# Pairwise bilinear embedding interactions feeding a three-layer perceptron

A Trainium2 kernel in raw Bass, and a series of changes to it. Each change is traced through the code, then its result is given.

The kernel works through four chunks of 512 batch rows. Pool gathers embedding rows into a ten-slot ring, the PE transposes them, and the Scalar and Vector engines split them into high and low parts in `p` while `q` keeps the full value; weights get the same split, granule by granule, through five slots. For 200 pairs of tiles per chunk, the PE multiplies into three PSUM slots, the Vector engine multiplies the result by `q` into the `product` ring, and the PE sums over partitions into `z_ps`, which the Scalar engine copies to `z` block by block. Three dense layers then run on the PE and Scalar engine. Counting semaphores order the engines, several of them started with an amount of free slots such as `FREE_X` and `FREE_P`.

## The inputs

The reference program's inputs, by name, type and shape:

~~~text
dense_ctx: float32 [2048, 16]
ids: int32 [2048, 40]
tbl_0: float32 [12500, 64]
tbl_1: float32 [1000, 64]
tbl_2: float32 [1250, 64]
tbl_3: float32 [1000, 64]
tbl_4: float32 [12500, 64]
tbl_5: float32 [12500, 64]
tbl_6: float32 [1250, 64]
tbl_7: float32 [1250, 64]
tbl_8: float32 [12500, 64]
tbl_9: float32 [1250, 64]
tbl_10: float32 [125000, 64]
tbl_11: float32 [125000, 64]
tbl_12: float32 [1000, 64]
tbl_13: float32 [12500, 64]
tbl_14: float32 [1250, 64]
tbl_15: float32 [12500, 64]
tbl_16: float32 [12500, 64]
tbl_17: float32 [12500, 64]
tbl_18: float32 [1000, 64]
tbl_19: float32 [12500, 64]
tbl_20: float32 [1250, 64]
tbl_21: float32 [12500, 64]
tbl_22: float32 [1250, 64]
tbl_23: float32 [1000, 64]
tbl_24: float32 [1000, 64]
tbl_25: float32 [12500, 64]
tbl_26: float32 [12500, 64]
tbl_27: float32 [12500, 64]
tbl_28: float32 [1000, 64]
tbl_29: float32 [1250, 64]
tbl_30: float32 [1000, 64]
tbl_31: float32 [1250, 64]
tbl_32: float32 [1000, 64]
tbl_33: float32 [12500, 64]
tbl_34: float32 [1250, 64]
tbl_35: float32 [1000, 64]
tbl_36: float32 [12500, 64]
tbl_37: float32 [1250, 64]
tbl_38: float32 [1250, 64]
tbl_39: float32 [1250, 64]
W_top1: float32 [796, 512]
b_top1: float32 [512]
W_top2: float32 [512, 256]
b_top2: float32 [256]
W_top3: float32 [256, 1]
L0_rec_param: float32 [64, 780, 64]
~~~

## The kernel

This version passes the check below.

~~~python
import numpy as np
import concourse.bass as bass
import concourse.mybir as mybir
FIELDS, E, BATCH, DENSE = 40, 64, 2048, 16
H1, H2 = 512, 256
P = 128
B = 512
CHUNKS = BATCH // B
ROWT = B // P
KP = FIELDS // 2
TILES = [(k, i) for k in range(KP) for i in range(2 * k + 1)]
NT = len(TILES)
NP = NT // 2
WT = 4
NW = NT // WT
ZT = 64
NZ = -(-NT // ZT)
LAST_ROWS_FREE = 8
G_SLOTS, Q_SLOTS, W_SLOTS, T_SLOTS, R_SLOTS = 10, 4, 5, 3, 4
W_ON_VECTOR = (1, 3)
W_ON_POOL = tuple(s for s in range(W_SLOTS) if s not in W_ON_VECTOR)
RED_LAG = 2
def pair_index(i, j):
    return i * FIELDS - i * (i + 1) // 2 + j - i - 1
def z_row(t, half):
    block, u = divmod(t, ZT)
    return block * P + 32 * (u % 4) + 2 * (u // 4) + half
EARLY_K = 4
EARLY_W = 4
def prep_at(k):
    return (k * k - 12) // 2
def low_at(k):
    return min(prep_at(k) + 1, k * k // 2)
def build(nc, dense_t, ids, tables, w_tiles, w1, b1, w2, b2, w3, y):
    from contextlib import ExitStack
    f32, f32r, i32 = mybir.dt.float32, mybir.dt.float32r, mybir.dt.int32
    ALU, ACT = mybir.AluOpType, mybir.ActivationFunctionType
    with ExitStack() as ctx:
        def sb(name, shape, dt=f32):
            return ctx.enter_context(nc.sbuf_tensor(name, shape, dt))
        def sem(name):
            return ctx.enter_context(nc.semaphore(name))
        ids_all = sb("ids_all", [P, BATCH // P, FIELDS], i32)
        ids_early = sb("ids_early", [P, ROWT, FIELDS // 2], i32)
        ids_late = sb("ids_late", [P, ROWT, FIELDS // 2], i32)
        rows = sb("rows", [P, G_SLOTS, ROWT, 2 * E])
        ident = sb("ident", [P, 8 + P])
        ones = sb("ones", [P, 62])
        q = sb("q", [P, Q_SLOTS, B])
        p = sb("p", [P, FIELDS - 1, B], f32r)
        w_raw = sb("w_raw", [P, W_SLOTS, WT * P])
        w_hi = sb("w_hi", [P, W_SLOTS, WT * P], f32r)
        w_lo = sb("w_lo", [P, W_SLOTS, WT * P], f32r)
        product = sb("product", [P, R_SLOTS, 2, B])
        z = sb("z", [P, NZ, B])
        dense_sb = sb("dense_sb", [DENSE, B])
        w1_sb = sb("w1_sb", [P, NZ, H1])
        w2_sb = sb("w2_sb", [P, H1 // P, H2])
        w3_sb = sb("w3_sb", [P, H2 // P])
        b1_sb = sb("b1_sb", [P, H1 // P])
        b2_sb = sb("b2_sb", [P, H2 // P])
        h1 = sb("h1", [P, H1 // P, B])
        h2 = z[:, 0:H2 // P, :]
        y_sb = sb("y_sb", [1, BATCH])
        t_ps = ctx.enter_context(nc.psum_tensor("t_ps", [P, T_SLOTS, 2, B], f32))
        z_ps = ctx.enter_context(nc.psum_tensor("z_ps", [P, B], f32))
        x_ps = ctx.enter_context(nc.psum_tensor("x_ps", [P, B], f32))
        ids_in = sem("ids_in")
        layers_in = sem("layers_in")
        dense_in = sem("dense_in")
        y_out = sem("y_out")
        ident_ready = sem("ident_ready")
        ones_ready = sem("ones_ready")
        ids_ready = sem("ids_ready")
        lookups_begun = sem("lookups_begun")
        raw_in = [sem(f"raw_in{s}") for s in range(W_SLOTS)]
        rows_in = [sem(f"rows_in{s}") for s in range(G_SLOTS)]
        x_ready = sem("x_ready")
        lo_vector = sem("lo_vector")
        lo_pool = sem("lo_pool")
        FREE_X, FREE_V, FREE_P, FREE_L = G_SLOTS, len(W_ON_VECTOR), len(W_ON_POOL), 2
        e_hi = sem("e_hi")
        e_ready = sem("e_ready")
        hi_ready = sem("hi_ready")
        t_ready = sem("t_ready")
        product_ready = sem("product_ready")
        summed = sem("summed")
        z_ready = sem("z_ready")
        layer_ps = sem("layer_ps")
        layer_sb = sem("layer_sb")
        PIECES = H1 // P + H2 // P + 1
        block = ctx.enter_context(nc.Block())
        def lo_of(g):
            turn, s = divmod(g, W_SLOTS)
            if s in W_ON_VECTOR:
                return lo_vector, len(W_ON_VECTOR) * KW, len(W_ON_VECTOR) * turn + W_ON_VECTOR.index(s), FREE_V
            return lo_pool, len(W_ON_POOL) * KW, len(W_ON_POOL) * turn + W_ON_POOL.index(s), FREE_P
        def layer_bank(piece):
            return t_ps[:, piece // 2 % T_SLOTS, piece % 2, :]
        KW = NW // W_SLOTS
        @block.sync
        def _(sp):
            sp.dma_start(ids_all[:], ids.rearrange("(t p) f -> p t f", p=P)).then_inc(ids_in, 16)
            def load_granules(c, j):
                for s in range(W_SLOTS):
                    free, _, n, _ = lo_of(s)
                    per_turn = len(W_ON_VECTOR) if s in W_ON_VECTOR else len(W_ON_POOL)
                    sp.wait_ge(free, c * (per_turn * KW) + j * per_turn + (n + 1))
                    col = j * (W_SLOTS * WT * P) + s * WT * P
                    for half in range(2):
                        sp.dma_start(w_raw[64 * half:64 * half + 64, s, :], w_tiles[:, bass.ds(col, WT * P)])\
                          .then_inc(raw_in[s], 16)
            load_granules(0, 0)
            sp.dma_start(w1_sb[:], w1).then_inc(layers_in, 16)
            sp.dma_start(b1_sb[:], b1).then_inc(layers_in, 16)
            sp.dma_start(w2_sb[:], w2).then_inc(layers_in, 16)
            sp.dma_start(b2_sb[:], b2).then_inc(layers_in, 16)
            sp.dma_start(w3_sb[:], w3).then_inc(layers_in, 16)
            with sp.Fori(1, KW) as j:
                load_granules(0, j)
            with sp.Fori(1, CHUNKS) as c:
                with sp.Fori(0, KW) as j:
                    load_granules(c, j)
        @block.gpsimd
        def _(pool):
            def copy_ids(c, late, nth):
                dst = ids_late if late else ids_early
                src = ids_all[:, bass.ds(c * ROWT, ROWT), (FIELDS // 2) * late:(FIELDS // 2) * (late + 1)]
                nc.gpsimd.tensor_copy(dst[:], src).then_inc(ids_ready, 1)
                pool.wait_ge(ids_ready, nth)
                pool.sem_inc(lookups_begun, 1)
            def lookup(c, k, m):
                t, h = divmod(m, 2)
                if m == 0:
                    pool.wait_ge(x_ready, c * KP + (k + 1))
                    pool.sem_inc(lookups_begun, 1)
                late, col = divmod(2 * k + h, FIELDS // 2)
                idx = (ids_late if late else ids_early)[:, t, col:col + 1]
                nc.gpsimd.indirect_dma_start(
                    rows[:, k % G_SLOTS, t, h * E:(h + 1) * E], None, tables[2 * k + h],
                    bass.IndirectOffsetOnAxis(idx, axis=0)).then_inc(rows_in[k % G_SLOTS], 16)
            def low_weights(c, g):
                s = g % W_SLOTS
                pool.wait_ge(hi_ready, c * NW + (g + 1))
                nc.gpsimd.tensor_tensor(w_lo[:, s, :], w_raw[:, s, :], w_hi[:, s, :].bitcast(f32),
                                        ALU.subtract).then_inc(lo_pool, 1)
            def chunk(c, first, last):
                for n in range(NP):
                    if n == 0 and not first:
                        copy_ids(c, 1, c * 2 + 2)
                    if n == NP // 2 and not last:
                        copy_ids(c + 1, 0, c * 2 + 3)
                    for k in range(KP):
                        for m in range(2 * ROWT):
                            if k >= KP // 2 or first:
                                at = (k - KP // 2) * 10 + m if not first else min(max(0, (k * k - 12) // 2 - 12), 9 * k)
                                if at == n:
                                    lookup(c, k, m)
                            if k < KP // 2 and not last and NP // 2 + 10 * k + m == n:
                                lookup(c + 1, k, m)
                    for g in range(NW):
                        if g % W_SLOTS in W_ON_POOL and max(0, 2 * g - 5) == n:
                            low_weights(c, g)
            pool.wait_ge(ids_in, 16)
            copy_ids(0, 0, 1)
            copy_ids(0, 1, 2)
            pool.sem_inc(lo_pool, FREE_P)
            nc.gpsimd.memset(ident[:], 0.0).then_inc(ident_ready, 1)
            pool.wait_ge(ident_ready, 1)
            nc.gpsimd.affine_select(out=ident[:], in_=ident[:], compare_op=ALU.not_equal, fill=1.0, base=8,
                                    pattern=[[-1, 8 + P]], channel_multiplier=1).then_inc(ident_ready, 1)
            pool.wait_ge(ident_ready, 2)
            chunk(0, True, False)
            with pool.Fori(1, CHUNKS - 1) as c:
                chunk(c, False, False)
            chunk(CHUNKS - 1, False, True)
        @block.scalar
        def _(act):
            def high_parts(c, k):
                act.wait_ge(x_ready, c * KP + (FREE_X + k + 1))
                if k >= Q_SLOTS:
                    act.wait_ge(product_ready, c * NP + (k - Q_SLOTS + 1) ** 2 // 2 + 1)
                x = x_ps[:, :]
                nc.scalar.copy(p[0:64, 2 * k, :], x[0:64, :])
                if 2 * k + 1 < FIELDS - 1:
                    nc.scalar.copy(p[64:128, 2 * k + 1, :], x[64:128, :])
                nc.scalar.copy(q[:, k % Q_SLOTS, :], x).then_inc(e_hi, 1)
            def high_weights(c, g):
                s = g % W_SLOTS
                if g >= W_SLOTS:
                    act.wait_ge(t_ready, c * NP + 2 * (g - W_SLOTS) + 2)
                act.wait_ge(raw_in[s], c * (32 * KW) + 32 * (g // W_SLOTS + 1))
                nc.scalar.copy(w_hi[:, s, :], w_raw[:, s, :]).then_inc(hi_ready, 1)
            def keep_z(c, block_):
                act.wait_ge(summed, c * NP + min((block_ + 1) * ZT // 2, NP))
                nc.scalar.copy(z[:, block_, :], z_ps[:, :]).then_inc(z_ready, 1)
            def chunk(c, last):
                act.dma_start(dense_sb[:], dense_t[:, bass.ds(c * B, B)]).then_inc(dense_in, 16)
                for n in range(NP):
                    for k in range(EARLY_K, KP):
                        if prep_at(k) == n:
                            high_parts(c, k)
                    for g in range(EARLY_W, NW):
                        if max(0, 2 * g - 6) == n:
                            high_weights(c, g)
                    for blk in range(NZ - 1):
                        if (blk + 1) * ZT // 2 + RED_LAG == n:
                            keep_z(c, blk)
                keep_z(c, NZ - 1)
                if not last:
                    for g in range(EARLY_W):
                        high_weights(c + 1, g)
                act.wait_ge(layers_in, 80)
                for m in range(H1 // P):
                    if not last:
                        high_parts(c + 1, m)
                    act.wait_ge(layer_ps, c * PIECES + (m + 1))
                    nc.scalar.activation(h1[:, m, :], layer_bank(m), ACT.Relu, bias=b1_sb[:, m:m + 1])\
                      .then_inc(layer_sb, 1)
                for m in range(H2 // P):
                    act.wait_ge(layer_ps, c * PIECES + (H1 // P + m + 1))
                    nc.scalar.activation(h2[:, m, :], layer_bank(H1 // P + m), ACT.Relu, bias=b2_sb[:, m:m + 1])\
                      .then_inc(layer_sb, 1)
                act.wait_ge(layer_ps, c * PIECES + PIECES)
                nc.scalar.copy(y_sb[:, bass.ds(c * B, B)], layer_bank(PIECES - 1)[0:1, :]).then_inc(layer_sb, 1)
            act.sem_inc(layer_sb, FREE_L)
            for g in range(EARLY_W):
                high_weights(0, g)
            for k in range(EARLY_K):
                high_parts(0, k)
            with act.Fori(0, CHUNKS - 1) as c:
                chunk(c, False)
            chunk(CHUNKS - 1, True)
            act.wait_ge(layer_sb, CHUNKS * PIECES + FREE_L)
            act.dma_start(y, y_sb[:]).then_inc(y_out, 16)
            act.wait_ge(y_out, 16)
        @block.vector
        def _(dve):
            def low_parts(c, k):
                dve.wait_ge(e_hi, c * KP + (k + 1))
                x = x_ps[:, :]
                last = nc.vector.tensor_tensor(p[64:128, 2 * k, :], x[0:64, :], p[0:64, 2 * k, :].bitcast(f32),
                                               ALU.subtract)
                if 2 * k + 1 < FIELDS - 1:
                    last = nc.vector.tensor_tensor(p[0:64, 2 * k + 1, :], x[64:128, :],
                                                   p[64:128, 2 * k + 1, :].bitcast(f32), ALU.subtract)
                last.then_inc(e_ready, 1)
            def low_weights(c, g):
                s = g % W_SLOTS
                dve.wait_ge(hi_ready, c * NW + (g + 1))
                nc.vector.tensor_tensor(w_lo[:, s, :], w_raw[:, s, :], w_hi[:, s, :].bitcast(f32),
                                        ALU.subtract).then_inc(lo_vector, 1)
            def products(c, n):
                k0, k1 = TILES[2 * n][0], TILES[2 * n + 1][0]
                if n >= R_SLOTS:
                    dve.wait_ge(summed, c * NP + (n - R_SLOTS + 1))
                dve.wait_ge(t_ready, c * NP + (n + 1))
                out, t = product[:, n % R_SLOTS, :, :], t_ps[:, n % T_SLOTS, :, :]
                if k0 == k1:
                    both = q[:, k0 % Q_SLOTS:k0 % Q_SLOTS + 1, :].to_broadcast([P, 2, B])
                    nc.vector.tensor_tensor(out, t, both, ALU.mult).then_inc(product_ready, 1)
                else:
                    nc.vector.tensor_tensor(out[:, 0, :], t[:, 0, :], q[:, k0 % Q_SLOTS, :], ALU.mult)
                    nc.vector.tensor_tensor(out[:, 1, :], t[:, 1, :], q[:, k1 % Q_SLOTS, :], ALU.mult)\
                      .then_inc(product_ready, 1)
            dve.sem_inc(lo_vector, FREE_V)
            nc.vector.memset(ones[:], 0.0).then_inc(ones_ready, 1)
            dve.wait_ge(ones_ready, 1)
            nc.vector.memset(ones[0:64, 30:31], 1.0).then_inc(ones_ready, 1)
            nc.vector.memset(ones[64:128, 31:32], 1.0).then_inc(ones_ready, 1)
            def chunk(c, last):
                for n in range(NP):
                    for k in range(EARLY_K, KP):
                        if low_at(k) == n:
                            low_parts(c, k)
                    for g in range(NW):
                        if g % W_SLOTS in W_ON_VECTOR and max(0, 2 * g - 5) == n:
                            low_weights(c, g)
                    products(c, n)
                if not last:
                    for k in range(EARLY_K):
                        low_parts(c + 1, k)
            for k in range(EARLY_K):
                low_parts(0, k)
            with dve.Fori(0, CHUNKS - 1) as c:
                chunk(c, False)
            chunk(CHUNKS - 1, True)
        @block.tensor
        def _(pe):
            def transpose_rows(c, k):
                if k >= 1:
                    pe.wait_ge(e_ready, c * KP + k)
                pe.wait_ge(rows_in[k % G_SLOTS],
                           c * (KP // G_SLOTS * 128) + 128 * (k // G_SLOTS + 1))
                for t in range(ROWT):
                    last = nc.tensor.transpose(x_ps[:, t * P:(t + 1) * P],
                                               rows[:, k % G_SLOTS, t, :], ident[:, 8:8 + P])
                last.then_inc(x_ready, 1)
            def multiply(c, n):
                g = 2 * n // WT
                if 2 * n % WT == 0:
                    done, per_chunk, nth, start = lo_of(g)
                    pe.wait_ge(done, c * per_chunk + (start + nth + 1))
                if n >= T_SLOTS:
                    pe.wait_ge(product_ready, c * NP + (n - T_SLOTS + 1))
                for h in range(2):
                    k, i = TILES[2 * n + h]
                    if i == 0:
                        pe.wait_ge(e_ready, c * KP + (k + 1))
                    w = slice((2 * n + h) % WT * P, ((2 * n + h) % WT + 1) * P)
                    nc.tensor.matmul(t_ps[:, n % T_SLOTS, h, :], w_lo[:, g % W_SLOTS, w], p[:, i, :],
                                     start=True, stop=False)
                    last = nc.tensor.matmul(t_ps[:, n % T_SLOTS, h, :], w_hi[:, g % W_SLOTS, w], p[:, i, :],
                                            start=False, stop=True)
                last.then_inc(t_ready, 1)
            def sum_features(c, n):
                if 2 * n == (NZ - 1) * ZT:
                    pe.wait_ge(dense_in, c * 16 + 16)
                pe.wait_ge(product_ready, c * NP + (n + 1))
                for h in range(2):
                    blk, u = divmod(2 * n + h, ZT)
                    group, s = u % 4, u // 4
                    if u == 0 and blk >= 1:
                        pe.wait_ge(z_ready, c * NZ + blk)
                    last_of_group = min(ZT, NT - blk * ZT) // 4 - 1
                    last = nc.tensor.matmul(z_ps[32 * group:32 * group + 32, :],
                                            ones[:, 30 - 2 * s:62 - 2 * s], product[:, n % R_SLOTS, h, :],
                                            start=(s == 0), stop=(s == last_of_group))
                    if blk == NZ - 1 and u == 0:
                        nc.tensor.matmul(z_ps[0:32, :], ident[0:DENSE, 0:32], dense_sb[:, :],
                                         start=False, stop=False)
                last.then_inc(summed, 1)
            def layer(c, first_piece, pieces, weights, x, kt, early):
                for m in range(pieces):
                    piece = first_piece + m
                    if early:
                        transpose_rows(c + 1, m)
                    for j in range(kt):
                        last = nc.tensor.matmul(layer_bank(piece), weights[:, j, m * P:(m + 1) * P],
                                                x[:, j, :], start=(j == 0), stop=(j == kt - 1))
                    last.then_inc(layer_ps, 1)
            pe.sem_inc(x_ready, FREE_X)
            pe.wait_ge(ident_ready, 2)
            pe.wait_ge(ones_ready, 3)
            def chunk(c, last):
                pe.wait_ge(layer_sb, c * PIECES + FREE_L)
                for n in range(NP):
                    for k in range(EARLY_K, KP):
                        if prep_at(k) == n:
                            transpose_rows(c, k)
                    multiply(c, n)
                    if n % 2 and n > RED_LAG:
                        sum_features(c, n - RED_LAG - 1)
                        sum_features(c, n - RED_LAG)
                for n in range(NP - RED_LAG, NP):
                    sum_features(c, n)
                pe.wait_ge(layers_in, 80)
                pe.wait_ge(z_ready, c * NZ + NZ)
                layer(c, 0, H1 // P, w1_sb, z, NZ, not last)
                pe.wait_ge(layer_sb, c * PIECES + (FREE_L + H1 // P))
                layer(c, H1 // P, H2 // P, w2_sb, h1, H1 // P, False)
                pe.wait_ge(layer_sb, c * PIECES + (FREE_L + PIECES - 1))
                for j in range(H2 // P):
                    mm = nc.tensor.matmul(layer_bank(PIECES - 1)[0:1, :], w3_sb[:, j:j + 1], h2[:, j, :],
                                          start=(j == 0), stop=(j == H2 // P - 1))
                mm.then_inc(layer_ps, 1)
            for k in range(EARLY_K):
                transpose_rows(0, k)
            with pe.Fori(0, CHUNKS - 1) as c:
                chunk(c, False)
            chunk(CHUNKS - 1, True)
def kernel(**inputs):
    import concourse.bacc as bacc
    from concourse.bass_utils import run_bass_kernel_spmd
    a = {n: np.asarray(v) for n, v in inputs.items()}
    param = a["L0_rec_param"]
    w_tiles = np.zeros((E, NT, 2, E), param.dtype)
    w1 = np.zeros((NZ * P, H1), a["W_top1"].dtype)
    for t, (k, i) in enumerate(TILES):
        for half in range(2):
            if i < 2 * k + half:
                w_tiles[:, t, half] = param[:, pair_index(i, 2 * k + half)].T
                w1[z_row(t, half)] = a["W_top1"][pair_index(i, 2 * k + half)]
    at = (NZ - 1) * P + LAST_ROWS_FREE
    w1[at:at + DENSE] = a["W_top1"][FIELDS * (FIELDS - 1) // 2:]
    def by_partition(x):
        return np.ascontiguousarray(x.reshape(-1, P, x.shape[-1]).transpose(1, 0, 2))
    arrays = {
        "dense_t": np.ascontiguousarray(a["dense_ctx"].T),
        "ids": np.ascontiguousarray(a["ids"]),
        "w_tiles": w_tiles.reshape(E, NT * P),
        "w1": by_partition(w1),
        "b1": np.ascontiguousarray(a["b_top1"].reshape(-1, P).T),
        "w2": by_partition(a["W_top2"]),
        "b2": np.ascontiguousarray(a["b_top2"].reshape(-1, P).T),
        "w3": np.ascontiguousarray(a["W_top3"].reshape(-1, P).T),
    }
    for f in range(FIELDS):
        arrays[f"tbl_{f}"] = np.ascontiguousarray(a[f"tbl_{f}"])
    nc = bacc.Bacc("TRN2", target_bir_lowering=False, num_devices=1)
    d = {n: nc.dram_tensor(n, v.shape, mybir.dt.from_np(v.dtype), kind="ExternalInput").ap()
         for n, v in arrays.items()}
    y = nc.dram_tensor("y", (1, BATCH), mybir.dt.float32, kind="ExternalOutput").ap()
    build(nc, d["dense_t"], d["ids"], [d[f"tbl_{f}"] for f in range(FIELDS)], d["w_tiles"],
          d["w1"], d["b1"], d["w2"], d["b2"], d["w3"], y)
    r = run_bass_kernel_spmd(nc, [arrays], core_ids=[0])
    return r.results[0]["y"].reshape(BATCH, 1)
~~~

## The check

Each version is built for the chip and then run in the instruction-level simulator with its race detector on. The run must end, and the outputs must be finite and agree with the reference within bounds. A version can fail by a data race (a PSUM bank conflict among them), a semaphore race, a deadlock, NaN or inf, wrong values, a read of memory that it has not written, or a refusal by the build. The simulator fills memory that was never written with NaN and refuses most reads of bytes that still belong to an earlier tile.

## Change 1, to the kernel above

~~~diff
--- before.py
+++ after.py
@@ -16,10 +16,10 @@
 ZT = 64
 NZ = -(-NT // ZT)
 LAST_ROWS_FREE = 8
-G_SLOTS, Q_SLOTS, W_SLOTS, T_SLOTS, R_SLOTS = 10, 4, 5, 3, 4
+G_SLOTS, Q_SLOTS, W_SLOTS, T_SLOTS, R_SLOTS = 10, 4, 5, 3, 6
 W_ON_VECTOR = (1, 3)
 W_ON_POOL = tuple(s for s in range(W_SLOTS) if s not in W_ON_VECTOR)
-RED_LAG = 2
+SUMS = 4
 def pair_index(i, j):
     return i * FIELDS - i * (i + 1) // 2 + j - i - 1
 def z_row(t, half):
@@ -53,15 +53,15 @@
         w_lo = sb("w_lo", [P, W_SLOTS, WT * P], f32r)
         product = sb("product", [P, R_SLOTS, 2, B])
         z = sb("z", [P, NZ, B])
+        h1 = product[:, 0:H1 // P // 2, :, :].rearrange("p s h b -> p (s h) b")
         dense_sb = sb("dense_sb", [DENSE, B])
         w1_sb = sb("w1_sb", [P, NZ, H1])
         w2_sb = sb("w2_sb", [P, H1 // P, H2])
         w3_sb = sb("w3_sb", [P, H2 // P])
         b1_sb = sb("b1_sb", [P, H1 // P])
         b2_sb = sb("b2_sb", [P, H2 // P])
-        h1 = sb("h1", [P, H1 // P, B])
         h2 = z[:, 0:H2 // P, :]
-        y_sb = sb("y_sb", [1, BATCH])
+        y_sb = sb("y_sb", [1, B])
         t_ps = ctx.enter_context(nc.psum_tensor("t_ps", [P, T_SLOTS, 2, B], f32))
         z_ps = ctx.enter_context(nc.psum_tensor("z_ps", [P, B], f32))
         x_ps = ctx.enter_context(nc.psum_tensor("x_ps", [P, B], f32))
@@ -204,7 +204,7 @@
                         if max(0, 2 * g - 6) == n:
                             high_weights(c, g)
                     for blk in range(NZ - 1):
-                        if (blk + 1) * ZT // 2 + RED_LAG == n:
+                        if (blk + 1) * ZT // 2 + 1 == n:
                             keep_z(c, blk)
                 keep_z(c, NZ - 1)
                 if not last:
@@ -222,7 +222,10 @@
                     nc.scalar.activation(h2[:, m, :], layer_bank(H1 // P + m), ACT.Relu, bias=b2_sb[:, m:m + 1])\
                       .then_inc(layer_sb, 1)
                 act.wait_ge(layer_ps, c * PIECES + PIECES)
-                nc.scalar.copy(y_sb[:, bass.ds(c * B, B)], layer_bank(PIECES - 1)[0:1, :]).then_inc(layer_sb, 1)
+                nc.scalar.copy(y_sb[:], layer_bank(PIECES - 1)[0:1, :]).then_inc(layer_sb, 1)
+                act.wait_ge(layer_sb, c * PIECES + (FREE_L + PIECES))
+                act.dma_start(y[:, bass.ds(c * B, B)], y_sb[:]).then_inc(y_out, 16)
+                act.wait_ge(y_out, c * 16 + 16)
             act.sem_inc(layer_sb, FREE_L)
             for g in range(EARLY_W):
                 high_weights(0, g)
@@ -231,9 +234,6 @@
             with act.Fori(0, CHUNKS - 1) as c:
                 chunk(c, False)
             chunk(CHUNKS - 1, True)
-            act.wait_ge(layer_sb, CHUNKS * PIECES + FREE_L)
-            act.dma_start(y, y_sb[:]).then_inc(y_out, 16)
-            act.wait_ge(y_out, 16)
         @block.vector
         def _(dve):
             def low_parts(c, k):
@@ -349,10 +349,10 @@
                         if prep_at(k) == n:
                             transpose_rows(c, k)
                     multiply(c, n)
-                    if n % 2 and n > RED_LAG:
-                        sum_features(c, n - RED_LAG - 1)
-                        sum_features(c, n - RED_LAG)
-                for n in range(NP - RED_LAG, NP):
+                    if n % SUMS == 0 and n > 0:
+                        for s in range(n - SUMS, n):
+                            sum_features(c, s)
+                for n in range(NP - SUMS, NP):
                     sum_features(c, n)
                 pe.wait_ge(layers_in, 80)
                 pe.wait_ge(z_ready, c * NZ + NZ)
~~~

The change lays `h1` over the first two slots of a six-slot `product` ring, sums features four pairs at a time, and shrinks `y_sb` to one chunk, stored at each chunk's end. Two things are to be checked: whether every access to `product` and `h1` in their shared bytes is ordered across the chunk boundary, and whether the `summed`, `product_ready` and `z_ready` waits always let `sum_features`, `products` and `keep_z` proceed.

`h1` covers `product` slots 0 and 1, last filled in a chunk by pairs 198 and 199. `sum_features` reads them ahead of the layer matmuls, and the Trainium skill's TensorE page says matmuls complete in program order. So `act.wait_ge(layer_ps, c * PIECES + (m + 1))` puts every ring read before the `h1` write. The second layer reads `h1` after its `layer_sb` wait. In the next chunk pairs 0 to 5 skip the `summed` wait, yet each waits on `t_ready` from a multiply behind those reads. The shared bytes are ordered on both sides.

Groups at n = 4, 8, …, 196 sum pairs 0 to 195, and the tail sums 196 to 199. `multiply` at n needs products through n - 3, hence `summed` at n - 8, and at least n - 4 sums precede it. A group's last product, n - 1, needs n - 6; n - 4 are done. `keep_z` for block b stands at 32(b+1) + 1 and needs 32(b+1) sums, issued after multiply 32(b+1). The sum that waits on `z_ready` follows multiply 32(b+1) + 4. Every wait is met.

Verdict: it passes the check.

Result: the version passed the check.

## Change 2, on top of change 1

~~~diff
--- before.py
+++ after.py
@@ -17,9 +17,10 @@
 NZ = -(-NT // ZT)
 LAST_ROWS_FREE = 8
 G_SLOTS, Q_SLOTS, W_SLOTS, T_SLOTS, R_SLOTS = 10, 4, 5, 3, 6
-W_ON_VECTOR = (1, 3)
+W_ON_VECTOR = (3,)
 W_ON_POOL = tuple(s for s in range(W_SLOTS) if s not in W_ON_VECTOR)
 SUMS = 4
+LAG = 1
 def pair_index(i, j):
     return i * FIELDS - i * (i + 1) // 2 + j - i - 1
 def z_row(t, half):
@@ -144,6 +145,10 @@
                 pool.wait_ge(hi_ready, c * NW + (g + 1))
                 nc.gpsimd.tensor_tensor(w_lo[:, s, :], w_raw[:, s, :], w_hi[:, s, :].bitcast(f32),
                                         ALU.subtract).then_inc(lo_pool, 1)
+            def lookup_at(k, m, first):
+                if first:
+                    return 0 if k < 4 else min(max(k * k // 2 - 12, 4 * k - 15), 11 * k // 2)
+                return (k - KP // 2) * 10 + m if k >= KP // 2 else -1
             def chunk(c, first, last):
                 for n in range(NP):
                     if n == 0 and not first:
@@ -152,15 +157,17 @@
                         copy_ids(c + 1, 0, c * 2 + 3)
                     for k in range(KP):
                         for m in range(2 * ROWT):
-                            if k >= KP // 2 or first:
-                                at = (k - KP // 2) * 10 + m if not first else min(max(0, (k * k - 12) // 2 - 12), 9 * k)
-                                if at == n:
-                                    lookup(c, k, m)
+                            if lookup_at(k, m, first) == n:
+                                lookup(c, k, m)
                             if k < KP // 2 and not last and NP // 2 + 10 * k + m == n:
                                 lookup(c + 1, k, m)
+                        if first and n == 0 and k < 2:
+                            for g in FIRST_LOWS[k]:
+                                low_weights(c, g)
                     for g in range(NW):
-                        if g % W_SLOTS in W_ON_POOL and max(0, 2 * g - 5) == n:
+                        if g % W_SLOTS in W_ON_POOL and max(0, 2 * g - 5) == n and not (first and g < 3):
                             low_weights(c, g)
+            FIRST_LOWS = [[g for g in gs if g in W_ON_POOL] for gs in ((0,), (1, 2))]
             pool.wait_ge(ids_in, 16)
             copy_ids(0, 0, 1)
             copy_ids(0, 1, 2)
@@ -204,7 +211,7 @@
                         if max(0, 2 * g - 6) == n:
                             high_weights(c, g)
                     for blk in range(NZ - 1):
-                        if (blk + 1) * ZT // 2 + 1 == n:
+                        if (blk + 1) * ZT // 2 + LAG == n:
                             keep_z(c, blk)
                 keep_z(c, NZ - 1)
                 if not last:
@@ -349,10 +356,10 @@
                         if prep_at(k) == n:
                             transpose_rows(c, k)
                     multiply(c, n)
-                    if n % SUMS == 0 and n > 0:
-                        for s in range(n - SUMS, n):
+                    if (n - LAG + 1) % SUMS == 0 and n - LAG + 1 >= SUMS:
+                        for s in range(n - LAG + 1 - SUMS, n - LAG + 1):
                             sum_features(c, s)
-                for n in range(NP - SUMS, NP):
+                for n in range((NP - LAG) // SUMS * SUMS, NP):
                     sum_features(c, n)
                 pe.wait_ge(layers_in, 80)
                 pe.wait_ge(z_ready, c * NZ + NZ)
~~~

The change gives weight slot 1 to the Pool engine, reschedules the first chunk's lookups with its first `low_weights` calls among them, and expresses the summing delay through `LAG`. Two things are to be checked: whether Pool's `low_weights` order matches the `lo_pool` counts that `lo_of` gives, and whether each first-chunk `lookup` is reached without Pool waiting on `x_ready` or `hi_ready` for work that depends on Pool.

`W_ON_POOL` becomes (0, 1, 2, 4), so `lo_of` numbers granules 0, 1, 2, 4, 5, 6, 7, 9 as 0 to 7, on top of `FREE_P`, which is 4. `FIRST_LOWS` is [[0], [1, 2]]: at n = 0 Pool issues granule 0 after the k = 0 lookups, then 1 and 2 after those of k = 1, and `g < 3` keeps the later loop from repeating them. Granule 4 follows at n = 3 and granule 5 at n = 5. Order and count agree.

Granules 0 to 2 need `hi_ready` at most 3, from `high_weights` calls that open the Scalar queue and wait only on `raw_in`. A later granule, at n = 2g - 5, needs every `high_parts` up to index 2g - 6; lookups for k = 4 to 9 stand at 1, 5, 9, 13, 20, 28 against `prep_at` of 2, 6, 12, 18, 26, 34, and later ones lead by more or equal margins. Lookups below k = 10 pass on `FREE_X`. The last, k = 19 at n = 104, needs transpose 9 at PE index 34, so granules through 16, queued by n = 27. Pool never waits on work queued behind the wait.

Verdict: it passes the check.

Result: the version passed the check.

## Change 3, on top of change 2

~~~diff
--- before.py
+++ after.py
@@ -19,8 +19,8 @@
 G_SLOTS, Q_SLOTS, W_SLOTS, T_SLOTS, R_SLOTS = 10, 4, 5, 3, 6
 W_ON_VECTOR = (3,)
 W_ON_POOL = tuple(s for s in range(W_SLOTS) if s not in W_ON_VECTOR)
-SUMS = 4
-LAG = 1
+SUMS = 2
+LAG = 2
 def pair_index(i, j):
     return i * FIELDS - i * (i + 1) // 2 + j - i - 1
 def z_row(t, half):
@@ -159,15 +159,13 @@
                         for m in range(2 * ROWT):
                             if lookup_at(k, m, first) == n:
                                 lookup(c, k, m)
+                        if first and n == 0 and k < 2:
+                            low_weights(c, 2 * k)
                             if k < KP // 2 and not last and NP // 2 + 10 * k + m == n:
                                 lookup(c + 1, k, m)
-                        if first and n == 0 and k < 2:
-                            for g in FIRST_LOWS[k]:
-                                low_weights(c, g)
                     for g in range(NW):
-                        if g % W_SLOTS in W_ON_POOL and max(0, 2 * g - 5) == n and not (first and g < 3):
+                        if g % W_SLOTS in W_ON_POOL and max(0, 2 * g - 5) == n and not (first and g in (0, 2)):
                             low_weights(c, g)
-            FIRST_LOWS = [[g for g in gs if g in W_ON_POOL] for gs in ((0,), (1, 2))]
             pool.wait_ge(ids_in, 16)
             copy_ids(0, 0, 1)
             copy_ids(0, 1, 2)
~~~

The change sets `SUMS` and `LAG` to 2, replaces `FIRST_LOWS` with `low_weights(c, 2 * k)` at the first chunk's start, and places that call before the next-chunk `lookup` test. Two things are to be checked: whether `lookup(c + 1, k, m)` is still issued for every `k` below `KP // 2` and every `m`, and whether Pool's increments of `lo_pool` follow the granule order that `lo_of` assumes.

The next-chunk test is now indented under `if first and n == 0 and k < 2:`. There n is 0 and m is left at 7, so `NP // 2 + 10 * k + m` is 107 or 117 and never equals n. No `lookup(c + 1, k, m)` is issued. `transpose_rows(1, 0)` would wait for `rows_in[0]` at 384 against 256 supplied, while Pool's `lookup(1, 10, 0)` waits on that transpose. This stall lies behind all 200 multiplies of the first chunk.

`lo_of` numbers granules 0, 1, 2 in that order. At n = 0 Pool issues granule 0, granule 2, the lookups for k = 2 and 3, and only then granule 1, from the loop that skips `(0, 2)`. `lo_pool` starts at 4 and reaches 6 after granules 0 and 2. SP, reloading slot 1 in `load_granules(0, 1)`, waits for exactly 6. Its DMA may then overwrite `w_raw` slot 1 before granule 1's subtract has read it. That subtract waits only on `hi_ready` at 2, which orders it after the slot's first load and not against the reload. This falls in the second weight turn's loads, well before the stall: a data race on `w_raw`.

Verdict: it fails with a data race.

Result: the version failed with a data race.

~~~text
RaceCondition: Single-core race (core 0)
READ(w_raw) without proper synchronization with prior op WRITE(w_raw) that updates raw_in1 to 48, but this READ only waited on raw_in1 >= 32. The prior op is SDMA packets on HWDGE queue of SP (qSPDynamicHW) engines 0,1,2,3,4,5,6,7,8,9,10,11,12,13,14,15 (#18 on engine 0).
Prior Instruction I-96 :  SP DMACopy out=[dt.float32@w_raw_set+512:[[2560, 64], [1, 512]], R64[SP_bcreg0_lo:SP_bcreg0_hi]] in=[dt.float32@w_tiles_set:R[SP_tmp_94][[51200, 64], [1, 512]], R64[SP_bcreg0_lo:SP_bcreg0_hi]] queue=qSPDynamicHW mode=Copy oob_is_err=True cce_op=AluOpType.bypass single_packet=False ant_dge_precooked=False  update:S[raw_in1]+=16
[cut]
~~~

## Change 4, on top of change 2

~~~diff
--- before.py
+++ after.py
@@ -17,10 +17,10 @@
 NZ = -(-NT // ZT)
 LAST_ROWS_FREE = 8
 G_SLOTS, Q_SLOTS, W_SLOTS, T_SLOTS, R_SLOTS = 10, 4, 5, 3, 6
-W_ON_VECTOR = (3,)
+W_ON_VECTOR = (1, 3)
 W_ON_POOL = tuple(s for s in range(W_SLOTS) if s not in W_ON_VECTOR)
-SUMS = 4
-LAG = 1
+SUMS = 2
+LAG = 2
 def pair_index(i, j):
     return i * FIELDS - i * (i + 1) // 2 + j - i - 1
 def z_row(t, half):
@@ -31,7 +31,7 @@
 def prep_at(k):
     return (k * k - 12) // 2
 def low_at(k):
-    return min(prep_at(k) + 1, k * k // 2)
+    return min(prep_at(k) + 2, k * k // 2)
 def build(nc, dense_t, ids, tables, w_tiles, w1, b1, w2, b2, w3, y):
     from contextlib import ExitStack
     f32, f32r, i32 = mybir.dt.float32, mybir.dt.float32r, mybir.dt.int32
@@ -147,7 +147,7 @@
                                         ALU.subtract).then_inc(lo_pool, 1)
             def lookup_at(k, m, first):
                 if first:
-                    return 0 if k < 4 else min(max(k * k // 2 - 12, 4 * k - 15), 11 * k // 2)
+                    return 0 if k < 4 else max(k * k // 2 - 12, 4 * k - 15) if k < 9 else 7 * k - 36 + m
                 return (k - KP // 2) * 10 + m if k >= KP // 2 else -1
             def chunk(c, first, last):
                 for n in range(NP):
@@ -159,7 +159,7 @@
                         for m in range(2 * ROWT):
                             if lookup_at(k, m, first) == n:
                                 lookup(c, k, m)
-                            if k < KP // 2 and not last and NP // 2 + 10 * k + m == n:
+                            if k < KP // 2 and not last and NP // 2 + (8 if first else 10) * k + m == n:
                                 lookup(c + 1, k, m)
                         if first and n == 0 and k < 2:
                             for g in FIRST_LOWS[k]:
@@ -201,9 +201,11 @@
             def keep_z(c, block_):
                 act.wait_ge(summed, c * NP + min((block_ + 1) * ZT // 2, NP))
                 nc.scalar.copy(z[:, block_, :], z_ps[:, :]).then_inc(z_ready, 1)
-            def chunk(c, last):
+            def chunk(c, first, last):
                 act.dma_start(dense_sb[:], dense_t[:, bass.ds(c * B, B)]).then_inc(dense_in, 16)
                 for n in range(NP):
+                    if n == NP // 2 and not first:
+                        act.wait_ge(y_out, c * 16)
                     for k in range(EARLY_K, KP):
                         if prep_at(k) == n:
                             high_parts(c, k)
@@ -232,15 +234,16 @@
                 nc.scalar.copy(y_sb[:], layer_bank(PIECES - 1)[0:1, :]).then_inc(layer_sb, 1)
                 act.wait_ge(layer_sb, c * PIECES + (FREE_L + PIECES))
                 act.dma_start(y[:, bass.ds(c * B, B)], y_sb[:]).then_inc(y_out, 16)
-                act.wait_ge(y_out, c * 16 + 16)
             act.sem_inc(layer_sb, FREE_L)
             for g in range(EARLY_W):
                 high_weights(0, g)
             for k in range(EARLY_K):
                 high_parts(0, k)
-            with act.Fori(0, CHUNKS - 1) as c:
-                chunk(c, False)
-            chunk(CHUNKS - 1, True)
+            chunk(0, True, False)
+            with act.Fori(1, CHUNKS - 1) as c:
+                chunk(c, False, False)
+            chunk(CHUNKS - 1, False, True)
+            act.wait_ge(y_out, CHUNKS * 16)
         @block.vector
         def _(dve):
             def low_parts(c, k):
@@ -343,6 +346,8 @@
                     if early:
                         transpose_rows(c + 1, m)
                     for j in range(kt):
+                        if first_piece > 0 and m == 0:
+                            pe.wait_ge(layer_sb, c * PIECES + (FREE_L + first_piece - kt + j + 1))
                         last = nc.tensor.matmul(layer_bank(piece), weights[:, j, m * P:(m + 1) * P],
                                                 x[:, j, :], start=(j == 0), stop=(j == kt - 1))
                     last.then_inc(layer_ps, 1)
@@ -364,10 +369,9 @@
                 pe.wait_ge(layers_in, 80)
                 pe.wait_ge(z_ready, c * NZ + NZ)
                 layer(c, 0, H1 // P, w1_sb, z, NZ, not last)
-                pe.wait_ge(layer_sb, c * PIECES + (FREE_L + H1 // P))
                 layer(c, H1 // P, H2 // P, w2_sb, h1, H1 // P, False)
-                pe.wait_ge(layer_sb, c * PIECES + (FREE_L + PIECES - 1))
                 for j in range(H2 // P):
+                    pe.wait_ge(layer_sb, c * PIECES + (FREE_L + PIECES - H2 // P + j))
                     mm = nc.tensor.matmul(layer_bank(PIECES - 1)[0:1, :], w3_sb[:, j:j + 1], h2[:, j, :],
                                           start=(j == 0), stop=(j == H2 // P - 1))
                 mm.then_inc(layer_ps, 1)
~~~

The change returns weight slot 1 to the Vector engine, retimes sums, `low_parts` and first-chunk lookups, defers the `y_out` wait, and splits the `layer_sb` waits per slice. Two things are to be checked: whether each new `layer_sb` threshold covers the `h1` or `h2` slice its matmul reads, and whether Pool's retimed lookups never wait on `x_ready` for transposes that need `low_weights` queued behind them.

The Scalar engine increments `layer_sb` for `h1` slices 0 to 3, `h2` slices 0 and 1, then y, from a base of 7c + 2. In the second layer `first_piece` and `kt` are both 4, so the wait at j is 7c + 2 + j + 1: slice j of `h1` is written. Piece m = 1 follows all four waits. The last layer waits for 7c + 2 + 5 + j, which counts four `h1` slices and `h2` through slice j. Its bank is piece 0's, already read out. `y_sb` is rewritten only after `act.wait_ge(y_out, c * 16)`, so the deferred store is complete.

From k = 9 lookups start at 7k - 36, and only m = 0 waits. k = 19 at n = 97 needs transpose 9 at PE index 34, so granules through 16; Pool's last share, 15, was queued at n = 25. `lookup(1, 9, 0)` at n = 172 needs transpose 19, so granules through 86; Pool's 85 was queued at 165. In the other direction, k = 9 is closest: its last lookup, at 34, equals `prep_at(9)`, and the `low_weights` depending on it starts at 35. No circle forms.

Verdict: it passes the check.

Result: the version passed the check.

## Change 5, on top of change 2

~~~diff
--- before.py
+++ after.py
@@ -20,7 +20,7 @@
 W_ON_VECTOR = (3,)
 W_ON_POOL = tuple(s for s in range(W_SLOTS) if s not in W_ON_VECTOR)
 SUMS = 4
-LAG = 1
+LAG = 2
 def pair_index(i, j):
     return i * FIELDS - i * (i + 1) // 2 + j - i - 1
 def z_row(t, half):
@@ -164,6 +164,8 @@
                         if first and n == 0 and k < 2:
                             for g in FIRST_LOWS[k]:
                                 low_weights(c, g)
+                            if k < KP // 2 and not last and NP // 2 + 10 * k + m == n:
+                                lookup(c + 1, k, m)
                     for g in range(NW):
                         if g % W_SLOTS in W_ON_POOL and max(0, 2 * g - 5) == n and not (first and g < 3):
                             low_weights(c, g)
~~~

The change raises `LAG` to 2 while `SUMS` stays 4, and adds a second next-chunk `lookup` test inside the first chunk's `FIRST_LOWS` block. Two things are to be checked: whether each next-chunk `lookup` is issued exactly once, so that the `rows_in` counts match `transpose_rows`, and whether the later `sum_features` calls cover every pair and let `products` advance through the `R_SLOTS` ring.

The existing test stays in the `m` loop. There `NP // 2 + 10 * k + m` takes 80 different values from 100 to 197, since m stays below 8, so each k under 10 and each m meets one n. The added copy runs only at n = 0 with m left at 7; its 107 and 117 never equal 0. Each next-chunk lookup is issued once. Eight lookups of 16 give a slot 128 for k and 128 for k + 10, matching the 256 per chunk in `transpose_rows`.

With `LAG` at 2, groups come at n = 5, 9, …, 197 and cover pairs 0 to 195; the tail starts at 198 // 4 * 4 = 196. The group at n = 4j + 1 ends with pair 4j - 1, whose product needs `summed` at 4j - 6, and 4j - 4 are done. `multiply` at n needs products through n - 3, hence n - 8 sums; at least n - 5 precede it. `keep_z` for block b needs 32(b+1) sums, issued after multiply 32(b+1) + 1, and the sum needing its `z_ready` follows multiply 32(b+1) + 5. The ring keeps advancing.

Verdict: it passes the check.

Result: the version passed the check.
